# A change to a kernel

A Trainium2 kernel in raw Bass. Each change is traced through the code before it is run; then its result is given, and at the end why.

## The inputs

The reference program's inputs, by name, type and shape:

~~~text
x: float32 [16, 512, 512]
ctx_1024: float32 [16, 512, 512]
mask_BxS2_bk0: bool [16, 512]
L0_attn_Wq: float32 [512, 512]
L0_attn_Wk: float32 [512, 512]
L0_attn_Wv: float32 [512, 512]
L0_attn_Wp: float32 [512, 512]
L0_attn_bp: float32 [512]
L0_attn_conv_w: float32 [512, 3]
L0_attn_conv_b: float32 [512]
L0_xattn_rms_scale: float32 [512]
L0_xattn_q_w: float32 [4, 512, 128]
L0_xattn_kv_w: float32 [2, 1, 512, 128]
L0_xattn_out_w: float32 [4, 128, 512]
L0_ffn_wf: float32 [512, 512]
L0_ffn_uf: float32 [512, 512]
L0_ffn_bf: float32 [512]
L0_ffn_wi: float32 [512, 512]
L0_ffn_ui: float32 [512, 512]
L0_ffn_bi: float32 [512]
L0_ffn_wc: float32 [512, 512]
L0_ffn_uc: float32 [512, 512]
L0_ffn_bc: float32 [512]
L0_ffn_wo: float32 [512, 512]
L0_ffn_uo: float32 [512, 512]
L0_ffn_bo: float32 [512]
L0_ffn_in_c: float32 [512]
~~~

## The kernel

This version passes the check below. Parts that the changes do not touch are left out, as marked.

~~~python
import math
from contextlib import ExitStack
import numpy as np
import concourse.bass as bass
from concourse import mybir
F32 = mybir.dt.float32
F32R = mybir.dt.float32r
U8 = mybir.dt.uint8
ALU = mybir.AluOpType
ACT = mybir.ActivationFunctionType
P = 128
class Scope(ExitStack):
# ... lines 13 to 22 left out
        self.sem, self.per, self.unit = nc.alloc_semaphore(name), per, unit
        ctx.semaphores.append(self.sem)
    def upto(self, b, k=None):
        k = self.per - 1 if k is None else k
        return (b * self.per + k + 1) * self.unit
class Ring:
# ... lines 29 to 31 left out
    def bank(self, n):
        return self.banks[n % len(self.banks)]
    def freed(self, s, n):
        for back in range(len(self.banks), 2 * len(self.frees), len(self.banks)):
            steps, prev = divmod(n - back, len(self.frees))
            event, k, lag = self.frees[prev]
            b = s + (steps - lag)
            if 0 <= b < self.batches:
                return event.sem, event.upto(b, k)
        return None
class Rota:
    def __init__(self, banks, frees, batches):
        self.banks, self.frees, self.batches = banks, frees, batches
    def bank(self, s, n):
        return self.banks[(s * len(self.frees) + n) % len(self.banks)]
    def freed(self, s, n):
        before = s * len(self.frees) + n - len(self.banks)
        while before >= -len(self.frees):
            step, job = divmod(before, len(self.frees))
            event, k, lag = self.frees[job]
            if 0 <= step - lag < self.batches:
                return event.sem, event.upto(step - lag, k)
            before -= len(self.banks)
        return None
class Item:
    def __init__(self, b, par):
        self.b, self.par = b, par
def pipeline(B, step, unroll=2):
# ... lines 60 to 64 left out
def pipeline3(B, step, unroll=2):
# ... lines 66 to 68 left out
def following(new, B, ahead=1):
# ... lines 70 to 84 left out
class Place:
    def __init__(self, nc, start):
        self.nc, self.offset = nc, start
    def tile(self, name, shape, dtype=F32):
        made = self.nc.alloc_sbuf_tensor_at(name, shape, dtype, offset=self.offset)
        self.offset += -(-math.prod(shape[1:]) * mybir.dt.size(dtype) // 32) * 32
        return made
    def split(self, name, shape):
        return Split(self.tile(name + "_hi", shape, F32R), self.tile(name + "_lo", shape, F32R))
def interleaved(row, c, chunks):
    return row.rearrange("p (m c) -> p c m", c=chunks)[:, c]
class Loader:
    def __init__(self, nc, ctx, tag, jobs, stages, chunks, ident, depth=2, spread=()):
        self.depth, self.spread = depth, spread
        self.jobs, self.stages, self.C, self.ident = jobs, stages, chunks, ident
# ... lines 100 to 105 left out
    def turn(self, pe, i, c, bank):
# ... lines 107 to 110 left out
        for o in range(self.C):
            raw = self.stages[i % len(self.stages)]
            part = interleaved(raw[:, o, :], c, self.C) if i in self.spread else raw[:, o, c * P:(c + 1) * P]
            mm = pe.transpose(bank[:, o * P:(o + 1) * P], part, self.ident[:, :])
# ... lines 115 to 121 left out
class Kernel:
    def __init__(self, nc, io, out, scratch1, scratch2):
        self.nc, self.io, self.out, self.x1, self.x2 = nc, io, out, scratch1, scratch2
        self.B, self.S, self.D = io["x"].shape
        self.C = self.D // P
        self.T = self.S // P
        self.place = Place(nc, -(-nc.sbuf_base // 32) * 32)
    def sb(self, ctx, name, shape, dtype=F32):
        return self.place.tile(name, shape, dtype)
# ... lines 131 to 134 left out
    def load_weights(self, tag, jobs, stage, first, rms_scale=None):
        nc, C, D = self.nc, self.C, self.D
        with Scope(self.nc) as ctx:
# ... lines 138 to 163 left out
            def _(pe):
                for i, (kind, parts, n, w) in enumerate(jobs):
# ... lines 166 to 168 left out
                    for c in range(C):
# ... lines 170 to 172 left out
                        for o in range(C):
                            mm = pe.transpose(banks[c][:, o * P:(o + 1) * P],
                                              stage[i % len(stage)][:, o, c * P:(c + 1) * P], self.ident[:, :])
# ... lines 176 to 194 left out
            def _(dve):
                first["dve"](dve)
                if rms_scale is not None:
                    dve.wait_ge(scale_in.sem, scale_in.upto(0))
                    dve.tensor_scalar(scale[:, :], scale[:, :], 1.0, None, ALU.add).then_inc(scale_one.sem, scale_one.unit)
# ... lines 200 to 230 left out
    def norm_variance(self, dve, N, b, kept=None):
# ... lines 232 to 237 left out
        dve.tensor_scalar(N.var_eps[:, :], mv[:, :, 1], 1e-5, None, ALU.add).then_inc(N.moments.sem, N.moments.unit)
# ... lines 239 to 249 left out
    def turn(self, pe, bank, src, c):
        for t in range(self.T):
            mm = pe.transpose(bank[:, t * P:(t + 1) * P], src[:, t, c * P:(c + 1) * P], self.ident[:, :])
        return mm
    def turn_interleaved(self, pe, bank, src, c):
        for t in range(self.T):
            mm = pe.transpose(bank[:, t * P:(t + 1) * P], interleaved(src[:, t, :], c, self.C), self.ident[:, :])
        return mm
    def shuffle(self, sp, to, src, event):
        for q in range(4):
            for r in range(4):
                sp.dma_start(to[32 * q:32 * (q + 1), :, r * P:(r + 1) * P],
                             src[32 * r:32 * (r + 1), :, q * P:(q + 1) * P]).then_inc(event.sem, event.unit)
    def turn_squares(self, dve, to, src, c):
        blocks = src[:, :, :].rearrange("p t (n c) -> p c (t n)", c=self.C)[:, c]
        return dve.transpose(to[:, c, :], blocks)
    def token_rows(self, dram, b):
        return dram[b, :, :].rearrange("(t p) d -> p t d", p=P)
    def constants(self, ctx):
        nc = self.nc
        self.ident = self.sb(ctx, "ident", [P, P])
        self.minus_half = self.sb(ctx, "minus_half", [P, 4])
        with Scope(self.nc) as c:
# ... lines 273 to 275 left out
            def _(pool):
                pool.memset(self.minus_half[:, :], -0.5)
                pool.memset(self.ident[:, :], 0.0).then_inc(zero.sem, zero.unit)
                pool.wait_ge(zero.sem, zero.upto(0))
                pool.affine_select(out=self.ident[:, :], in_=self.ident[:, :], compare_op=ALU.not_equal,
                                   fill=1.0, base=0, pattern=[[-1, P]], channel_multiplier=1)
    def phase_a(self, ctx):
        nc, io, B, C, T, D, S = self.nc, self.io, self.B, self.C, self.T, self.D, self.S
        HEADS = 16
        HD = D // HEADS
        HC = P // HD
        KVW = P + HC
        BLOCKS, IN_BANK = C * T, 3
        GROUPS = -(-BLOCKS // IN_BANK)
        blocks_of = lambda g: range(IN_BANK * g, min(IN_BANK * (g + 1), BLOCKS))
        with ExitStack() as held:
            sb = lambda n, s, d=F32: self.sb(ctx, f"a_{n}", s, d)
# ... lines 293 to 299 stand in the diff
            local0 = sb("local0", [P, C, S])
            xT = self.split(ctx, "a_xT", [P, C, S])
            local = [local0, sb("local1", [P, C, S])]
            v1 = sb("v1", [P, T, C, KVW])
            kv = sb("kv", [P, C, KVW])
            rden = sb("rden", [P, BLOCKS, HC])
            elu = sb("elu", [P, 2, D])
            self.place = Place(nc, self.base + 1024 * 152)
            z_sum = [sb(f"z_sum{i}", [P, S]) for i in range(2)]
# ... lines 309 to 317 stand in the diff
            N = self.norm_events(ctx, "a_ln")
            params = ev("params", 3, 16)
            first_in = [ev(f"first_in{t}", 1, 16) for t in range(T - 1)] + [N.loaded]
            built = ev("built", 6)
            shuffled, squared = ev("shuffled", 16, 16), ev("squared", C)
            xT_ps, xT_hi, xT_lo = ev("xT_ps", C), ev("xT_hi", C), ev("xT_lo", C)
            tap1, tap0, tap2 = ev("tap1", C), ev("tap0", C), ev("tap2", C)
# ... lines 325 to 331 stand in the diff
            self.a_x1, self.a_stored = x1_sb, stored
            def load(sp, b):
                if b == 1:
                    sp.wait_ge(xT_ps.sem, xT_ps.upto(0))
                if b >= 2:
                    sp.wait_ge(shuffled.sem, shuffled.upto(b - 2))
                sp.dma_start(x[:, :, :], self.token_rows(io["x"], b)).then_inc(N.loaded.sem, N.loaded.unit)
            def shuffle(sp, b):
                sp.wait_ge(N.normed.sem, N.normed.upto(b))
                if b >= 2:
                    sp.wait_ge(squared.sem, squared.upto(b - 2))
                self.shuffle(sp, x_shuffled, x, shuffled)
            def first_loads(sp):
                for t in range(T):
# ... lines 346 to 348 left out
                with nc.allow_non_contiguous_dma(reason="small parameters, once"):
                    sp.dma_start(conv_w[:, :, :], io["L0_attn_conv_w"].rearrange("(p c) k -> p c k", p=P)).then_inc(params.sem, params.unit)
                    sp.dma_start(conv_b[:, :], io["L0_attn_conv_b"].rearrange("(p c) -> p c", p=P)).then_inc(params.sem, params.unit)
                    sp.dma_start(bp[:, :], io["L0_attn_bp"].rearrange("(a n) -> a n", a=1).to_broadcast([P, D])).then_inc(params.sem, params.unit)
                raw.load(sp, WQ)
                raw.load(sp, WP)
            def first_masks(pool):
                keep = lambda ap, base, pattern, mult: pool.affine_select(
                    out=ap, in_=ap, compare_op=ALU.is_ge, fill=0.0, base=base, pattern=pattern, channel_multiplier=mult)
# ... lines 358 to 366 left out
                keep(own_head, HD - 1, [[0, 2], [HD, HC]], -1).then_inc(built.sem, built.unit)
                self.norm_power(pool, N, 0)
            def first_norm(dve):
                for t in range(T):
                    dve.wait_ge(first_in[t].sem, first_in[t].upto(0))
                    dve.bn_stats(N.st[:, t, :], x[:, t, :]).then_inc(N.moments.sem, N.moments.unit)
                self.norm_variance(dve, N, 0)
                self.norm_apply(dve, N, 0, x, N.scale, N.rstd)
            raw = Loader(nc, ctx, "aw", [(io[f"L0_attn_{n}"], w[n]) for n in ("Wk", "Wv", "Wq", "Wp")], (k, res, local[1], raw_p), C, self.ident, 3, spread=(0, 1, 2, 3))
            first = Rota(self.banks(held, "a_p", 5),
                         [(elu_out, t, 0) for t in range(T)] + [(v_sb, t, 0) for t in range(T)] + [(elu_out, T + c, 0) for c in range(C)]
                         + [(kv_sb, g, 0) for g in range(2)], B)
            K, V, Q, KV = 0, T, 2 * T, 2 * T + C
# ... lines 380 to 387 stand in the diff
                first_loads(sp)
                def step(new, old):
                    if following(new, B):
                        load(sp, new.b + 1)
                    if old:
                        if old.b >= 1:
                            sp.wait_ge(stored.sem, stored.upto(old.b - 1))
# ... lines 395 to 407 stand in the diff
                        self.b_load_x(sp, 0)
                        sp.wait_ge(z_f.sem, z_f.upto(B - 2))
                        self.b_load_query_weight(sp)
                        sp.wait_ge(kq_ps.sem, kq_ps.upto(B - 1))
                        self.b_load_memory_weight(sp)
                        sp.wait_ge(kv_ps.sem, kv_ps.upto(B - 1))
                        self.b_load_tables(sp)
                    if new and old:
                        sp.wait_ge(x1_sb.sem, x1_sb.upto(old.b))
                        sp.dma_start(self.token_rows(self.x1, old.b), res[:, :, :]).then_inc(stored.sem, stored.unit)
                pipeline(B, step)
            def store_last(sp):
                sp.wait_ge(x1_sb.sem, x1_sb.upto(B - 1))
                sp.dma_start(self.token_rows(self.x1, B - 1), res[:, :, :]).then_inc(stored.sem, stored.unit)
            self.a_store_last = store_last
            def gpsimd(pool):
# ... lines 424 to 426 left out
                def step(new, old):
# ... lines 428 to 431 left out
                    if old:
                        pool.wait_ge(res_in.sem, res_in.upto(old.b))
                        for t in range(T):
                            pool.tensor_tensor(res[:, t, :], res[:, t, :], bp[:, :], ALU.add).then_inc(res_bp.sem, res_bp.unit)
# ... lines 436 to 438 left out
            def scalar(act):
                def step(new, old):
# ... lines 441 to 461 left out
                    def z_high(c):
                        act.wait_ge(z_f.sem, z_f.upto(old.b, c))
# ... lines 464 to 466 left out
                        act.activation(z.high[:, c, :], z_sum[c % 2][:, :], ACT.Copy).then_inc(z_hi.sem, z_hi.unit)
# ... lines 468 to 515 left out
                def tokens_high(b, c):
                    if b == 0:
                        act.wait_ge(xT_ps.sem, xT_ps.upto(0, c))
                    else:
                        act.wait_ge(squared.sem, squared.upto(b - 1, c))
# ... lines 521 to 523 left out
                def middle_tap(b, c):
                    if b == 0:
                        act.wait_ge(xT_lo.sem, xT_lo.upto(b, c))
                    act.activation(local[b % 2][:, c, :], turned(b, c), ACT.Identity,
# ... lines 528 to 542 left out
            def residual(dve, b, t):
                dve.wait_ge(res_bp.sem, res_bp.upto(b, t))
                dve.wait_ge(out_ps.sem, out_ps.upto(b, t))
                dve.tensor_tensor(res[:, t, :], second.bank(b + 1, OUT + t)[:, :], res[:, t, :], ALU.add).then_inc(x1_sb.sem, x1_sb.unit)
            self.a_last_residual = lambda dve, t: residual(dve, B - 1, t)
            def vector(dve):
                first_norm(dve)
                def step(new, old):
# ... lines 551 to 554 left out
                    def elu_back(u):
# ... lines 556 to 559 left out
                                if new.b >= 1:
                                    dve.wait_ge(kv_ps.sem, kv_ps.upto(new.b - 1))
                            dst = k[:, u, :]
                        else:
                            if u == T and new.b >= 1:
                                dve.wait_ge(att_ps.sem, att_ps.upto(new.b - 1))
                            dst = q[:, u - T, :]
                        dve.scalar_tensor_tensor(out=dst, in0=bank[:, :], scalar=0.0, in1=elu[:, u % 2, :],
                                                            op0=ALU.max, op1=ALU.add).then_inc(elu_out.sem, elu_out.unit)
                    def attend(g):
                        n, blocks = len(blocks_of(g)), slice(blocks_of(g)[0], blocks_of(g)[-1] + 1)
                        bank = second.bank(s, ATT + g)[:, 0:n * KVW].rearrange("p (i e) -> p i e", i=n)
                        dve.wait_ge(att_ps.sem, att_ps.upto(old.b, g))
                        dve.tensor_scalar(rden[:, blocks, :], bank[:, :, P:KVW], 1e-6, None, ALU.max).then_inc(rden_sb.sem, rden_sb.unit)
# ... lines 574 to 583 stand in the diff
                        attend(0)
                    after = new.b + 1 if following(new, B) else None
                    if new:
                        elu_back(0)
                        weight_low(WV, 0)
                    if old is None:
                        outer_taps(0, 2)
                    if old:
                        attend(1)
                        attend(2)
                        attend(3)
                    if new:
                        elu_back(1)
                        weight_low(WV, 2)
# ... lines 598 to 610 left out
                        self.norm_tile(dve, N, after, x, 3)
                        self.norm_variance(dve, N, after)
                    if new is None:
                        for c in range(C):
                            self.b_memory_low(dve, c)
                    if new:
                        elu_back(3)
                        weight_low(WQ, 2)
                    if after:
                        self.norm_apply(dve, N, after, x, N.scale, N.rstd)
                    if new:
                        weight_low(WP, 0)
                        weight_low(WP, 2)
                    if old:
# ... lines 625 to 636 stand in the diff
                    if after:
                        dve.wait_ge(shuffled.sem, shuffled.upto(after - 1))
                        for c in range(C):
                            self.turn_squares(dve, turned_f, x_shuffled, c).then_inc(squared.sem, squared.unit)
                    if new is None:
                        self.b_normalise(dve)
                    if new:
                        for c in range(C):
                            elu_back(T + c)
                            if new.b == B - 1 and c == 1:
                                self.b_query_scale(dve)
                                self.b_norm_tile(dve, 0)
                                self.b_norm_tile(dve, 1)
                            if new.b == B - 1 and c == 2:
# ... lines 651 to 679 left out
                def outer_taps(b, c):
                    dve.wait_ge(tap1.sem, tap1.upto(b, c))
                    row, loc = turned(b, c), local[b % 2]
                    dve.scalar_tensor_tensor(out=loc[:, c, 1:S], in0=row[:, 0:S - 1], scalar=conv_w[:, c, 0:1],
                                                     in1=loc[:, c, 1:S], op0=ALU.mult, op1=ALU.add).then_inc(tap0.sem, tap0.unit)
                    dve.wait_ge(tap0.sem, tap0.upto(b, c))
                    dve.scalar_tensor_tensor(out=loc[:, c, 0:S - 1], in0=row[:, 1:S], scalar=conv_w[:, c, 2:3],
                                                     in1=loc[:, c, 0:S - 1], op0=ALU.mult, op1=ALU.add).then_inc(tap2.sem, tap2.unit)
# ... lines 688 to 699 left out
            def output(pe, b, t):
                if freed := second.freed(b + 1, OUT + t):
                    pe.wait_ge(*freed)
                bank = second.bank(b + 1, OUT + t)
# ... lines 704 to 709 left out
            def tensor(pe):
                pe.wait_ge(built.sem, built.upto(0))
                def step(new, old):
                    s = new.b if new else old.b + 1
                    def turn_weight(i, c):
                        if old is None:
                            raw.turn(pe, i, c, raw_bank(i, c))
                            raw.turn(pe, i, c + 1, raw_bank(i, c + 1))
                    def attend(t):
                        for c in range(C):
                            g, i = divmod(t * C + c, IN_BANK)
                            if t == 0 and c == 0:
                                if old.b == 0:
                                    pe.wait_ge(raw.split_lo.sem, raw.split_lo.upto(WP))
                                pe.wait_ge(elu_out.sem, elu_out.upto(old.b))
                                pe.wait_ge(kv_sb.sem, kv_sb.upto(old.b))
                            if i == 0 and (freed := second.freed(s, ATT + g)):
                                pe.wait_ge(*freed)
# ... lines 728 to 741 stand in the diff
                            if t:
                                self.b_turn_memory(pe, t - 1)
                        self.b_turn_memory(pe, C - 1)
                    if new:
                        for t in range(T):
                            if old:
                                attend(t)
                            if freed := first.freed(s, K + t):
                                pe.wait_ge(*freed)
                            if s == 0 and t >= 1:
                                pe.wait_ge(tap2.sem, tap2.upto(0, t - 1))
                            bank = first.bank(s, K + t)
                            for c in range(C):
# ... lines 755 to 757 left out
                            mm.then_inc(kq_ps.sem, kq_ps.unit)
                            turn_weight((WV, WQ)[t // 2], 2 * (t % 2))
                    for c in range(C):
                        if new:
                            t = c
                            if old is None and t == 0:
                                pe.wait_ge(raw.split_lo.sem, raw.split_lo.upto(WV))
                            if freed := first.freed(s, V + t):
                                pe.wait_ge(*freed)
                            if s == 0 and t == 0:
                                pe.wait_ge(tap2.sem, tap2.upto(0, C - 1))
                            bank = first.bank(s, V + t)
                            for i in range(C):
                                mm = product(pe, bank[:, :], xT[:, i, t * P:(t + 1) * P], w["Wv"][:, i, :], i == 0, i == C - 1)
# ... lines 772 to 779 stand in the diff
                        for o in range(C):
                            if freed := first.freed(s, Q + o):
                                pe.wait_ge(*freed)
                            bank = first.bank(s, Q + o)
                            for c in range(C):
                                mm = product(pe, bank[:, :], w["Wq"][:, c, o * P:(o + 1) * P], xT[:, c, :], c == 0, c == C - 1)
                            mm.then_inc(kq_ps.sem, kq_ps.unit)
                    if new:
                        pe.wait_ge(v_sb.sem, v_sb.upto(new.b))
                        pe.wait_ge(elu_out.sem, elu_out.upto(new.b, T - 1))
                        for g in range(2):
                            if freed := first.freed(s, KV + g):
                                pe.wait_ge(*freed)
                            bank = first.bank(s, KV + g)
# ... lines 794 to 816 left out
    def phase_b(self, ctx):
        nc, io, B, C, T, D, S = self.nc, self.io, self.B, self.C, self.T, self.D, self.S
        H, _, HD = io["L0_xattn_q_w"].shape
        BIG = 2.0 ** 100
        HALF = HD // 2
        J = H * T
        SLOTS = 4
        with ExitStack() as held:
            sb = lambda n, s, d=F32: self.sb(ctx, f"b_{n}", s, d)
            ev = lambda n, per=1, unit=1: Event(ctx, nc, f"b_{n}", per, unit)
            qw = self.split(ctx, "b_qw", [P, C, H * HD])
            kvw = self.split(ctx, "b_kvw", [P, C, 2 * HD])
            nT = self.split(ctx, "b_nT", [P, C, S])
            x = sb("x", [P, T, D])
            q = self.split(ctx, "b_q", [P, H, S])
            p = [self.split(ctx, f"b_p{i}", [P, T, S]) for i in range(2)]
            mem = sb("mem", [P, T, D])
            rope = sb("rope", [P, 4, S])
            soft = sb("soft", [P, SLOTS, S])
            ow = self.split(ctx, "b_ow", [P, H, D])
            k = [self.split(ctx, f"b_k{i}", [P, S]) for i in range(2)]
            v = [self.split(ctx, f"b_v{i}", [P, T, HD]) for i in range(2)]
            enc = self.split(ctx, "b_enc", [P, H, S])
            res = sb("res", [P, T, D])
            cos_q, sin_q = sb("cos_q", [P, S]), sb("sin_q", [P, S])
# ... lines 842 to 848 stand in the diff
            minus_top, row_sum, one_in_sum = sb("minus_top", [P, SLOTS]), sb("row_sum", [P, SLOTS]), sb("one_in_sum", [P, SLOTS])
            sumsq, mem_ms, mem_scale = sb("sumsq", [P, T]), sb("mem_ms", [P, T]), sb("mem_scale", [P, T])
            one_in_d, rms_eps = sb("one_in_d", [P, T]), sb("rms_eps", [P, T])
            n_sq, n_rms, n_scale = sb("n_sq", [P, T]), sb("n_rms", [P, T]), sb("n_scale", [P, T])
            N = self.norm_events(ctx, "b_ln")
# ... lines 854 to 860 stand in the diff
            qw_in, kvw_in, ow_in = ev("qw_in", H, 16), ev("kvw_in", 2, 16), ev("ow_in", 1, 16)
            w_hi, w_lo = ev("w_hi", 3 * C), ev("w_lo", 3 * C)
            QW, KVW, OW = 0, C, 2 * C
            mem_in, sq, ms, mem_n = ev("mem_in", 1, 16), ev("sq", T), ev("ms", 3), ev("mem_n", T)
            nscale = ev("nscale", 5)
            memT_ps, memT_hi, memT_lo = ev("memT_ps", C), ev("memT_hi", C), ev("memT_lo", C)
            kv_ps, v_hi, v_lo = ev("kv_ps", 2), ev("v_hi", 2), ev("v_lo", 2)
            k_rope = ev("k_rope", 8)
            kT_ps, k_hi, k_lo = ev("kT_ps"), ev("k_hi"), ev("k_lo")
            xT_ps, xT_hi, xT_lo = ev("xT_ps", C), ev("xT_hi", C), ev("xT_lo", C)
            q_ps, q_cos, q_swapped, q_sin, q_rope = ev("q_ps", H), ev("q_cos", H), ev("q_swapped", 2 * H), ev("q_sin", H), ev("q_rope", H)
            q_hi, q_lo = ev("q_hi", H), ev("q_lo", H)
            mask_in, mask_f = ev("mask_in", 1, 16), ev("mask_f")
            logit_ps, top_sb, p_exp, sum_one, p_norm = ev("logit_ps", J), ev("top_sb", J), ev("p_exp", J), ev("sum_one", J), ev("p_norm", J)
            pT_ps, p_hi, p_lo = ev("pT_ps", J), ev("p_hi", J), ev("p_lo", J)
            enc_ps, enc_hi, enc_lo = ev("enc_ps", H), ev("enc_hi", H), ev("enc_lo", H)
# ... lines 877 to 886 left out
            def load_mask(sp, b):
# ... lines 888 to 891 left out
                sp.dma_start(mask_u8[b % 2][:, :], io["mask_BxS2_bk0"][b, :].rearrange("(a s) -> a s", a=1).to_broadcast([P, S])).then_inc(mask_in.sem, mask_in.unit)
            def mem_power(pool, b):
# ... lines 894 to 896 left out
                pool.tensor_tensor(mem_ms[:, :], mem_ms[:, :], rms_eps[:, :], ALU.add).then_inc(ms.sem, ms.unit)
# ... lines 898 to 901 left out
            def x_power(pool, b):
# ... lines 903 to 908 left out
                pool.tensor_tensor(n_sq[:, :], n_rms[:, :], rms_eps[:, :], ALU.add).then_inc(nscale.sem, nscale.unit)
# ... lines 910 to 930 left out
            def load_query_weight(sp):
                for h in range(H):
# ... lines 933 to 937 left out
            def load_output_weight(sp):
                sp.dma_start(raw_ow[:, :, :], io["L0_xattn_out_w"].rearrange("n h d -> h n d")).then_inc(ow_in.sem, ow_in.unit)
# ... lines 940 to 943 left out
            def constants(pool):
                pool.memset(one_in_d[:, :], 1.0 / D)
# ... lines 946 to 956 left out
            def output_weight_high(act, h):
                if h == 0:
                    act.wait_ge(ow_in.sem, ow_in.upto(0))
                act.activation(ow.high[:, h, :], raw_ow[:, h, :], ACT.Copy).then_inc(w_hi.sem, w_hi.unit)
            def query_scale(dve):
                dve.wait_ge(scale_in.sem, scale_in.upto(0))
                dve.tensor_scalar(rms_one[:, :], rms_scale[:, :], 1.0, None, ALU.add).then_inc(scale_one.sem, scale_one.unit)
# ... lines 964 to 973 left out
            def output_weight_low(dve, h):
                dve.wait_ge(w_hi.sem, w_hi.upto(0, OW + h))
                dve.tensor_tensor(ow.low[:, h, :], raw_ow[:, h, :], ow[:, h, :].high_f32(), ALU.subtract).then_inc(w_lo.sem, w_lo.unit)
# ... lines 977 to 989 left out
            KV, TOKENS, OUT, KT = 0, 2, 3, 2 + 2 * T
            Q, MEM = KT + 1, KT + 1 + H
# ... lines 992 to 994 left out
            jobs += [(k_lo, 0, 0)] + [(q_cos, h, 0) for h in range(H)] + [(memT_lo, c, -1) for c in range(C)]
# ... lines 996 to 1009 left out
            def turn_memory(pe, s, b, c):
                if freed := turns.freed(s, MEM + c):
                    pe.wait_ge(*freed)
# ... lines 1013 to 1025 left out
            def tile(b, j):
                return (b * J + j) % SLOTS
# ... lines 1028 to 1106 left out
            def scalar(act):
                def step(s, new, old, fin):
# ... lines 1109 to 1126 left out
                    def values_high(g):
# ... lines 1128 to 1130 left out
                        act.activation(v[new.par].high[:, 2 * g:2 * g + 2, :],
# ... lines 1132 to 1138 left out
                    def keys_high():
# ... lines 1140 to 1142 left out
                        act.activation(k[new.par].high[:, :], turns.bank(s, KT)[:, :], ACT.Copy).then_inc(k_hi.sem, k_hi.unit)
# ... lines 1144 to 1228 left out
            def vector(dve):
                dve.wait_ge(params.sem, params.upto(0))
                def step(s, new, old, fin):
# ... lines 1232 to 1235 left out
                    def masked(b, j):
# ... lines 1237 to 1243 left out
                        dve.tensor_tensor_reduce(out=soft[:, at, :], in0=logit_banks[j % 2][:, :], in1=mask_row[b % 2][:, :],
                                                 scale=-1.0, scalar=3e38, op0=ALU.add, op1=ALU.min,
# ... lines 1246 to 1255 left out
                    def residual(t):
# ... lines 1257 to 1259 left out
                        dve.tensor_tensor(res[:, t, :], turns.bank(s, OUT + 2 * t)[:, :], res[:, t, :], ALU.add).then_inc(x2_sb.sem, x2_sb.unit)
# ... lines 1261 to 1263 left out
                    def keys(g):
# ... lines 1265 to 1267 left out
                        dve.tensor_tensor(v[new.par].low[:, tiles, :], bank[:, :, HD:2 * HD], v[new.par][:, tiles, :].high_f32(), ALU.subtract).then_inc(v_lo.sem, v_lo.unit)
# ... lines 1269 to 1275 left out
                        dve.tensor_tensor(k_f[:, tiles, :], k_f[:, tiles, :], swap, ALU.add).then_inc(k_rope.sem, k_rope.unit)
                    def keys_low():
                        dve.wait_ge(k_hi.sem, k_hi.upto(new.b))
                        dve.tensor_tensor(k[new.par].low[:, :], turns.bank(s, KT)[:, :], k[new.par][:, :].high_f32(), ALU.subtract).then_inc(k_lo.sem, k_lo.unit)
                    def mask():
# ... lines 1281 to 1283 left out
                        dve.tensor_scalar(mask_row[new.par][:, :], mask_u8[new.par][:, :], -1.0, BIG, ALU.add, ALU.mult).then_inc(mask_f.sem, mask_f.unit)
# ... lines 1285 to 1289 left out
                    def query_add(b, h):
                        dve.wait_ge(q_sin.sem, q_sin.upto(b, h))
                        dve.wait_ge(q_cos.sem, q_cos.upto(b, h))
                        dve.tensor_tensor(rope[:, h % 2, :], rope[:, h % 2, :], rope[:, 2 + h % 2, :], ALU.add).then_inc(q_rope.sem, q_rope.unit)
                    after = new.b + 1 if following(new, B) else None
                    for j in range(J):
# ... lines 1296 to 1374 left out
                        if s == B and j == 14:
# ... lines 1376 to 1378 left out
                            for c in range(C):
                                dve.tensor_scalar(self.c_start_f[:, c, :], self.c_start_f[:, c, :], self.c_in[:, c:c + 1], None,
                                                  ALU.add).then_inc(self.c_start_one.sem, self.c_start_one.unit)
# ... lines 1382 to 1394 left out
            def tensor(pe):
                def step(s, new, old, fin):
                    def bank_of(n):
                        if freed := turns.freed(s, n):
                            pe.wait_ge(*freed)
# ... lines 1400 to 1409 left out
                    def turn_p(j):
# ... lines 1411 to 1413 left out
                        for i in range(T):
                            mm = pe.transpose(pT_bank[:, i * P:(i + 1) * P], soft[:, tile(old.b, j), i * P:(i + 1) * P], self.ident[:, :])
                        mm.then_inc(pT_ps.sem, pT_ps.unit)
                    def encode(item, h, keys=range(T)):
# ... lines 1418 to 1422 left out
                        for i in keys:
                            mm = product(pe, enc_bank[:, :], v[item.par][:, i, :], p[h % 2][:, i, :], i == 0, i == T - 1)
# ... lines 1425 to 1442 left out
                    def out(t):
                        bank = bank_of(OUT + 2 * t)
# ... lines 1445 to 1448 left out
                        for h in range(H):
                            mm = product(pe, bank[:, :], enc[:, h, t * P:(t + 1) * P], ow[:, h, :], h == 0, h == H - 1)
                        mm.then_inc(out_ps.sem, out_ps.unit)
                    def turn_keys():
                        bank = bank_of(KT)
                        pe.wait_ge(k_rope.sem, k_rope.upto(new.b))
                        for t in range(T):
                            mm = pe.transpose(bank[:, t * P:(t + 1) * P], k_f[:, t, :], self.ident[:, :])
# ... lines 1457 to 1464 left out
                    for j in range(J):
# ... lines 1466 to 1503 left out
                        for i, c, bank in gate_weight(s, j) or ():
                            if (i, c) in ((0, 0), (0, 1), (4, 0), (4, 1)):
                                if freed := turns.freed(s, 2 * c):
                                    pe.wait_ge(*freed)
# ... lines 1508 to 1521 left out
    def phase_c(self, ctx):
        nc, io, B, C, T, D, S = self.nc, self.io, self.B, self.C, self.T, self.D, self.S
        GATES = "icf"
        with ExitStack() as held:
# ... lines 1526 to 1533 left out
            self.place = Place(nc, self.base + 1024 * 200)
# ... lines 1535 to 1562 left out
            def sync(sp):
                def step(new, old):
# ... lines 1565 to 1570 left out
                    if new and new.b == B - 1:
                        sp.wait_ge(turned_stored.sem, turned_stored.upto(B - 2))
                        out_w.load(sp, 1)
                        sp.dma_start(self.d_bo[:, :], io["L0_ffn_bo"].rearrange("(a n) -> a n", a=1).to_broadcast([P, D])).then_inc(self.d_bo_in.sem, self.d_bo_in.unit)
# ... lines 1575 to 1582 left out
            def scalar(act):
                def step(new, old):
# ... lines 1585 to 1590 left out
                    def split_new(j):
                        act.wait_ge(c_new.sem, c_new.upto(old.b, j))
                        act.activation(state[old.par].high[:, j, :], c_f[:, j, :], ACT.Copy).then_inc(c_hi.sem, c_hi.unit)
# ... lines 1594 to 1625 left out
            def vector(dve):
# ... lines 1627 to 1629 left out
                for c in range(C):
                    dve.tensor_scalar(c_f[:, c, :], c_f[:, c, :], c_in[:, c:c + 1], None, ALU.add).then_inc(start_f.sem, start_f.unit)
                dve.wait_ge(start_f.sem, start_f.upto(0))
                self.c_start_column(dve, 2, start_bank)
                def step(new, old):
# ... lines 1635 to 1639 left out
                    def update(j):
# ... lines 1641 to 1647 left out
                        dve.tensor_tensor(c_f[:, j, :], slot[0][:, :], slot[2][:, :], ALU.add).then_inc(c_new.sem, c_new.unit)
# ... lines 1649 to 1651 left out
                    def split_new(j):
                        dve.wait_ge(c_hi.sem, c_hi.upto(old.b, j))
                        dve.tensor_tensor(state[old.par].low[:, j, :], c_f[:, j, :], state[old.par][:, j, :].high_f32(), ALU.subtract).then_inc(c_lo.sem, c_lo.unit)
# ... lines 1655 to 1686 left out
            def tensor(pe):
                def step(new, old):
                    def part(j, weights, source, begins, ends):
                        for i, g in enumerate(GATES):
                            n = 3 * j + i
                            freed = gating.freed(old.b, n) if begins else None
                            if freed:
                                pe.wait_ge(*freed)
# ... lines 1695 to 1725 left out
                    def turn_output(i, first):
                        for c in (first, first + 1):
                            freed = turning.freed(B, c) if (i, first) == (0, 0) else None
                            if freed:
                                pe.wait_ge(*freed)
# ... lines 1731 to 1737 left out
                    else:
                        pe.wait_ge(xT_lo.sem, xT_lo.upto(old.b))
                        part(0, w, nT[old.par], True, False)
# ... lines 1741 to 1743 left out
                        part(0, u, state[1 - old.par], False, True)
                        if new is None:
                            turn_output(0, 2)
                        for j in range(1, C):
                            part(j, w, nT[old.par], True, False)
                            if new is None and j == 1:
                                turn_output(1, 0)
                            part(j, u, state[1 - old.par], False, True)
# ... lines 1752 to 1755 left out
    def phase_d(self, ctx):
        nc, io, B, C, T, D, S = self.nc, self.io, self.B, self.C, self.T, self.D, self.S
        X = 4
        with ExitStack() as held:
# ... lines 1760 to 1763 left out
            x = [sb(f"x{i}", [P, T, D]) for i in range(X)]
            self.place = Place(nc, self.base + 1024 * 48)
            turned = [sb("turned0", [P, C, S])] + self.d_turned[1:]
            nT = [self.d_nT0, self.split(ctx, "d_nT1", [P, C, S])]
            base = sb("base", [P, T, D])
            y = sb("y", [P, 2, D])
# ... lines 1770 to 1794 left out
            def sync(sp):
# ... lines 1796 to 1798 left out
                def step(new, old):
# ... lines 1800 to 1803 left out
                    if old and old.b < B - 1:
                        sp.wait_ge(out_sb.sem, out_sb.upto(old.b))
                        sp.dma_start(self.token_rows(self.out, old.b), x[old.par][:, :, :]).then_inc(stored.sem, stored.unit)
                    if old and old.b == B - 1:
                        for t in range(T):
                            sp.wait_ge(out_sb.sem, out_sb.upto(old.b, t))
                            sp.dma_start(self.token_rows(self.out, old.b)[:, t, :], x[old.par][:, t, :]).then_inc(stored.sem, stored.unit)
                pipeline(B, step, X)
                sp.wait_ge(stored.sem, stored.upto(B - 2 + T))
            def gpsimd(pool):
                def step(new, old):
                    if old and old.b < B - 1:
                        pool.wait_ge(rest_in.sem, rest_in.upto(old.b))
                        for t in range(T):
                            pool.wait_ge(y_tanh.sem, y_tanh.upto(old.b, t))
                            pool.tensor_tensor(x[old.par][:, t, :], x[old.par][:, t, :], y[:, t % 2, :], ALU.add).then_inc(out_sb.sem, out_sb.unit)
                pipeline(B, step, X)
            def scalar(act):
                def step(new, old):
                    for c in range(C):
                        if new and new.b >= 1:
# ... lines 1825 to 1830 left out
                            act.activation(nT[new.par % 2].high[:, c, :], turned[new.b % 3][:, c, :], ACT.Copy).then_inc(xT_hi.sem, xT_hi.unit)
# ... lines 1832 to 1836 left out
            def vector(dve):
                def add_bias():
                    dve.wait_ge(bo_in.sem, bo_in.upto(0))
                    for t in range(T):
                        dve.wait_ge(base_ps.sem, base_ps.upto(0, t))
                        dve.tensor_tensor(base[:, t, :], starting[t][:, :], bo[:, :], ALU.add).then_inc(base_sb.sem, base_sb.unit)
                    dve.wait_ge(base_sb.sem, base_sb.upto(0))
                def step(new, old):
                    if old and old.b == 0:
                        add_bias()
                    def low(c):
                        dve.wait_ge(xT_hi.sem, xT_hi.upto(new.b, c))
                        dve.tensor_tensor(nT[new.par % 2].low[:, c, :], turned[new.b % 3][:, c, :],
                                          nT[new.par % 2][:, c, :].high_f32(), ALU.subtract).then_inc(xT_lo.sem, xT_lo.unit)
                    def add_base(t):
# ... lines 1852 to 1854 left out
                        dve.tensor_tensor(y[:, t % 2, :], output.banks[t][:, :], base[:, t, :], ALU.add).then_inc(y_sb.sem, y_sb.unit)
                    def add_tokens(t):
# ... lines 1857 to 1859 left out
                        dve.tensor_tensor(x[old.par][:, t, :], x[old.par][:, t, :], y[:, t % 2, :], ALU.add).then_inc(out_sb.sem, out_sb.unit)
# ... lines 1861 to 1872 left out
            def tensor(pe):
                def take_over(event, item, k):
                    pe.wait_ge(event.sem, event.upto(item, k))
                def output_tile(b, t):
                    if b == 0:
                        take_over(*output_from[t])
                    if freed := output.freed(b, t):
                        pe.wait_ge(*freed)
# ... lines 1881 to 1901 left out
    def plan(self, ctx):
        nc, io, B, C, T, D, S = self.nc, self.io, self.B, self.C, self.T, self.D, self.S
        GATES = "icf"
        self.base = self.place.offset
        at = lambda kb: Place(nc, self.base + 1024 * kb)
        weights = at(0)
        self.c_w = {g: weights.split(f"c_w{g}", [P, C, D]) for g in GATES}
        self.c_u = {g: weights.split(f"c_u{g}", [P, C, D]) for g in GATES}
        raw = at(96)
        self.raw = [raw.tile(f"raw{i}", [P, C, D]) for i in range(2)]
        self.c_x = at(176).tile("c_x", [P, T, D])
# ... lines 1913 to 1919 left out
        self.d_wo = at(136).split("d_wo", [P, C, D])
        self.d_uo = Split(at(96).tile("d_uo_hi", [P, C, D], F32R), at(176).tile("d_uo_lo", [P, C, D], F32R))
        self.d_n0 = at(104).tile("d_n0", [P, T, D])
# ... lines 1923 to 1925 left out
        self.place = at(204)
# ... lines 1927 to 1931 left out
        ev = lambda n, per=1, unit=1: Event(ctx, nc, f"c_{n}", per, unit)
# ... lines 1933 to 1936 left out
        self.d_bo = self.sb(ctx, "d_bo", [P, D])
# ... lines 1938 to 1940 left out
        self.small = self.place.offset
        loader = lambda tag, jobs: Loader(nc, ctx, tag, jobs, self.raw, C, self.ident)
        self.c_loader = loader("cw", [(io[f"L0_ffn_{k}{g}"], t[g]) for k, t in (("w", self.c_w), ("u", self.c_u)) for g in GATES])
        self.d_loader = loader("dw", [(io["L0_ffn_wo"], self.d_wo), (io["L0_ffn_uo"], self.d_uo)])
    def run(self):
        with Scope(self.nc) as ctx:
            self.constants(ctx)
            self.plan(ctx)
            self.place = Place(self.nc, self.base)
            a = self.phase_a(ctx)
            self.place = Place(self.nc, self.base)
            b = self.phase_b(ctx)
            self.place = Place(self.nc, self.base + 1024 * 152)
            c = self.phase_c(ctx)
            self.place = Place(self.nc, self.base)
# ... lines 1956 to 1993 left out
    def c_turn(self, pe, b, c):
        if c == 0:
            pe.wait_ge(self.c_norm.normed.sem, self.c_norm.normed.upto(b))
        if freed := self.c_turning.freed(b, c):
            pe.wait_ge(*freed)
# ... lines 1999 to 2015 left out
    def c_start_column(self, dve, i, bank):
        diagonal = self.ident[:, :].rearrange("p (a n) -> p a n", a=1).to_broadcast([P, self.C, P])
# ... lines 2018 to 2020 left out
        dve.tensor_reduce(self.c_start_bias[:, i, :], self.c_diagonal[:, :, :], mybir.AxisListType.X, ALU.add).then_inc(self.c_start_sb.sem, self.c_start_sb.unit)
        dve.wait_ge(self.c_start_sb.sem, self.c_start_sb.upto(0, 3 * i + 1))
        dve.tensor_tensor(self.c_start_bias[:, i, :], self.c_start_bias[:, i, :], self.c_bias[:, i, :], ALU.add).then_inc(self.c_start_sb.sem, self.c_start_sb.unit)
# ... lines 2024 to 2029 left out
def tables(T, S, H):
    f32 = np.float32
    timescale = f32(10000.0) ** (f32(2.0 / H) * np.arange(H // 2, dtype=f32))
    angle = lambda start, n: (np.arange(start, start + n, dtype=f32)[:, None] / timescale).astype(f32)
    aq, ak, scale = angle(S, T).T, angle(0, S), f32(H ** -0.5)
# ... lines 2035 to 2041 left out
def kernel(**inputs):
# ... lines 2043 to 2046 left out
    B, S, D = inputs["x"].shape
    arrays.update({f"in_{n}": np.ascontiguousarray(t, np.float32)
                   for n, t in tables(S, inputs["ctx_1024"].shape[1], inputs["L0_xattn_q_w"].shape[2]).items()})
    io = {n[3:]: nc.dram_tensor(n, a.shape, mybir.dt.from_np(a.dtype), kind="ExternalInput").ap() for n, a in arrays.items()}
    out = nc.dram_tensor("out", (B, S, D), F32, kind="ExternalOutput").ap()
    x1, x2 = (nc.dram_tensor(n, (B, S, D), F32, kind="Internal").ap() for n in ("x1", "x2"))
    Kernel(nc, io, out, x1, x2).run()
    return run_bass_kernel_spmd(nc, [arrays], core_ids=[0]).results[0]["out"]
~~~

## The check

Each version is built for the chip and then run in the instruction-level simulator with its race detector on. The run must end, and the outputs must be finite and agree with the reference within bounds. A version can fail by a data race, a semaphore race, a deadlock, NaN or inf, wrong values, a read of memory that it has not written, or a refusal by the build. The simulator fills memory that was never written with NaN and refuses most reads of bytes that still belong to an earlier tile. The race detector takes semaphore waits and drains, with what follows from them, as order. Queue order serves between TensorE's matmuls and transposes, except in the row-tile case below; on another engine it does not order a compute instruction's write after an earlier compute instruction's read, whatever the distance. It also counts as data races, when nothing orders them, two engines on one PSUM bank and 32-partition quadrant, reads included; two matmuls from different row tiles of one tiling mode into one bank and quadrant; and two Pool instructions in which different Q7 cores both read or both write the same 16 partitions, the cores being counted from each operand's start partition. A wait on an engine's compute instruction covers its earlier compute instructions. Most reads of SBUF or PSUM bytes last written under another tensor's name are refused, padding included.

## Change 1, to the kernel above

~~~diff
--- before.py
+++ after.py
@@ -293,7 +293,7 @@
             ev = lambda n, per=1, unit=1: Event(ctx, nc, f"a_{n}", per, unit)
             w = {n: self.split(ctx, f"a_{n}", [P, C, D]) for n in ("Wq", "Wk", "Wv", "Wp")}
             q = sb("q", [P, C, S])
-            att = sb("att", [P, BLOCKS, P])
+            att = sb("att", [P, T, D])
             raw_p = Place(nc, self.place.offset).tile("a_raw_p", [P, C, D])
             z = self.split(ctx, "a_z", [P, C, S])
             x = sb("x", [P, T, D])
@@ -309,9 +309,11 @@
             bp = sb("bp", [P, D])
             x_shuffled = sb("x_shuffled", [P, T, D])
             turned_f = Place(nc, self.base + 1024 * 196).tile("a_turned_f", [P, C, S])
+            att_shuffled = Place(nc, self.base + 1024 * 184).tile("a_att_shuffled", [P, T, D])
             self.place = Place(nc, self.base + 1024 * 168)
             res = sb("res", [P, T, D])
             k = sb("k", [P, T, D])
+            self.place = Place(nc, self.base + 1024 * 166)
             kv_mask = sb("kv_mask", [P, 2, KVW])
             conv_w = sb("conv_w", [P, C, 3])
             conv_b = sb("conv_b", [P, C])
@@ -325,7 +327,8 @@
             kq_ps, v_ps = ev("kq_ps", T + C), ev("v_ps", T)
             elu_exp, elu_out = ev("elu_exp", 2 * (T + C)), ev("elu_out", T + C)
             v_sb, kv_ps, kv_sb = ev("v_sb", T), ev("kv_ps", 2), ev("kv_sb", 2)
-            att_ps, rden_sb, att_sb, attT_ps = ev("att_ps", GROUPS), ev("rden_sb", 2 * GROUPS), ev("att_sb", GROUPS), ev("attT_ps", C)
+            att_ps, rden_sb, att_sb = ev("att_ps", GROUPS), ev("rden_sb", 2 * GROUPS), ev("att_sb", GROUPS)
+            att_moved, attT = ev("att_moved", 16, 16), ev("attT", C)
             z_f, z_hi, z_lo = ev("z_f", C), ev("z_hi", C), ev("z_lo", C)
             out_ps, res_bp, x1_sb = ev("out_ps", T), ev("res_bp", T), ev("x1_sb", T)
             res_in, stored = ev("res_in", 1, 16), ev("stored", 1, 16)
@@ -380,8 +383,8 @@
             start_bank = lambda c: first.banks[c + 1]
             kq_bank = lambda s, u: first.bank(s, K + u if u < T else Q + u - T)
             second = Rota(self.banks(held, "a_r", 3),
-                          [(att_sb, g, 1) for g in range(GROUPS)] + [(z_f, c, 1) for c in range(C)] + [(x1_sb, t, 1) for t in range(T)], B)
-            ATT, TURNED, OUT = 0, GROUPS, GROUPS + C
+                          [(att_sb, g, 1) for g in range(GROUPS)] + [(x1_sb, t, 1) for t in range(T)], B)
+            ATT, OUT = 0, GROUPS
             raw_bank = lambda i, c: second.banks[(C * i + c) % 3]
             WK, WV, WQ, WP = range(4)
             def sync(sp):
@@ -395,13 +398,19 @@
                         else:
                             sp.wait_ge(raw.turned.sem, raw.turned.upto(WV))
                         sp.dma_start(res[:, :, :], self.token_rows(io["x"], old.b)).then_inc(res_in.sem, res_in.unit)
+                    if old:
+                        sp.wait_ge(att_sb.sem, att_sb.upto(old.b))
+                        if old.b >= 1:
+                            sp.wait_ge(attT.sem, attT.upto(old.b - 1))
+                        self.shuffle(sp, att_shuffled, att, att_moved)
                     if following(new, B):
                         shuffle(sp, new.b + 1)
                     if new and new.b == B - 1:
                         sp.wait_ge(shuffled.sem, shuffled.upto(B - 2))
                         self.b_load_mem(sp, 0)
+                        sp.wait_ge(tap2.sem, tap2.upto(B - 1))
                         self.b_load_scale(sp)
-                        sp.wait_ge(tap2.sem, tap2.upto(B - 1))
+                        sp.wait_ge(squared.sem, squared.upto(B - 2))
                         self.b_load_output_weight(sp)
                         sp.wait_ge(stored.sem, stored.upto(0))
                         sp.wait_ge(v_ps.sem, v_ps.upto(B - 1))
@@ -574,10 +583,10 @@
                         dve.wait_ge(rden_sb.sem, rden_sb.upto(old.b, 2 * g))
                         dve.reciprocal(rden[:, blocks, :], rden[:, blocks, :]).then_inc(rden_sb.sem, rden_sb.unit)
                         if g == 0 and old.b >= 1:
-                            dve.wait_ge(attT_ps.sem, attT_ps.upto(old.b - 1))
+                            dve.wait_ge(att_moved.sem, att_moved.upto(old.b - 1))
                         dve.wait_ge(rden_sb.sem, rden_sb.upto(old.b, 2 * g + 1))
                         heads = lambda ap: ap.rearrange("p i (h e) -> p i h e", h=HC)
-                        dve.tensor_tensor(heads(att[:, blocks, :]), heads(bank[:, :, 0:P]),
+                        dve.tensor_tensor(heads(att[:, :, :].rearrange("p t (c n) -> p (t c) n", c=C)[:, blocks, :]), heads(bank[:, :, 0:P]),
                                           rden[:, blocks, :].unsqueeze(3).broadcast_to([P, n, HC, HD]), ALU.mult).then_inc(att_sb.sem, att_sb.unit)
                     s = new.b if new else old.b + 1
                     if old:
@@ -625,12 +634,15 @@
                         def z_low(c):
                             dve.wait_ge(z_hi.sem, z_hi.upto(old.b, c))
                             dve.tensor_tensor(z.low[:, c, :], z_sum[c % 2][:, :], z[:, c, :].high_f32(), ALU.subtract).then_inc(z_lo.sem, z_lo.unit)
+                        dve.wait_ge(att_moved.sem, att_moved.upto(old.b))
                         for c in range(C):
-                            dve.wait_ge(attT_ps.sem, attT_ps.upto(old.b, c))
-                            dve.wait_ge(tap2.sem, tap2.upto(old.b, c))
                             if c >= 2 or old.b >= 1:
                                 dve.wait_ge(z_lo.sem, z_lo.upto(*divmod(old.b * C + c - 2, C)))
-                            dve.tensor_tensor(z_sum[c % 2][:, :], second.bank(s, TURNED + c)[:, :], local[old.par][:, c, :], ALU.add).then_inc(z_f.sem, z_f.unit)
+                            squares = att_shuffled[:, :, :].rearrange("p t (n c) -> p c (t n)", c=C)[:, c]
+                            dve.transpose(z_sum[c % 2][:, :], squares).then_inc(attT.sem, attT.unit)
+                            dve.wait_ge(attT.sem, attT.upto(old.b, c))
+                            dve.wait_ge(tap2.sem, tap2.upto(old.b, c))
+                            dve.tensor_tensor(z_sum[c % 2][:, :], z_sum[c % 2][:, :], local[old.par][:, c, :], ALU.add).then_inc(z_f.sem, z_f.unit)
                             if c >= 1:
                                 z_low(c - 1)
                         z_low(C - 1)
@@ -728,14 +740,6 @@
                             mm = pe.matmul(second.bank(s, ATT + g)[:, i * KVW:(i + 1) * KVW], q[:, c, t * P:(t + 1) * P], kv[:, c, :], start=True, stop=True)
                             if t * C + c == blocks_of(g)[-1]:
                                 mm.then_inc(att_ps.sem, att_ps.unit)
-                    def turn_att(c):
-                        if freed := second.freed(s, TURNED + c):
-                            pe.wait_ge(*freed)
-                        pe.wait_ge(att_sb.sem, att_sb.upto(old.b))
-                        for t in range(T):
-                            heads = att[:, t * C:(t + 1) * C, :].rearrange("p c n -> p (c n)")
-                            mm = pe.transpose(second.bank(s, TURNED + c)[:, t * P:(t + 1) * P], interleaved(heads, c, C), self.ident[:, :])
-                        mm.then_inc(attT_ps.sem, attT_ps.unit)
                     if new is None:
                         for t in range(T):
                             attend(t)
@@ -772,8 +776,6 @@
                             mm.then_inc(v_ps.sem, v_ps.unit)
                             if t < 2:
                                 turn_weight(WP, 2 * t)
-                        if old:
-                            turn_att(c)
                     if new:
                         if old is None:
                             pe.wait_ge(raw.split_lo.sem, raw.split_lo.upto(WQ))
@@ -842,7 +844,8 @@
             cos_k, sin_k = sb("cos_k", [P, T, HD]), sb("sin_k", [P, T, HD])
             k_swap = sb("k_swap", [P, S])
             k_f = sb("k_f", [P, T, HD])
-            mask_u8 = [sb(f"mask_u8{i}", [P, S], U8) for i in range(2)]
+            mask_place = Place(nc, self.base + 1024 * 196)
+            mask_u8 = [mask_place.tile(f"b_mask_u8{i}", [P, S], U8) for i in range(2)]
             mask_row = [sb(f"mask_row{i}", [P, S]) for i in range(2)]
             unused_sq = [sb(f"unused_sq{i}", [P, D], mybir.dt.bfloat16) for i in range(2)]
             carrier = sb("carrier", [P, SLOTS])
@@ -854,7 +857,7 @@
             rms_scale, rms_one = sb("rms_scale", [P, C]), sb("rms_one", [P, C])
             self.place = Place(nc, self.base + 1024 * 104)
             raw_qw, raw_kvw = sb("raw_qw", [P, C, H * HD]), sb("raw_kvw", [P, C, 2 * HD])
-            raw_ow = Place(nc, self.base + 1024 * 196).tile("b_raw_ow", [P, H, D])
+            raw_ow = Place(nc, self.base + 1024 * 160).tile("b_raw_ow", [P, H, D])
             params = ev("params", 4, 16)
             built = ev("built")
             scale_in, scale_one = ev("scale_in", 1, 16), ev("scale_one")
~~~

### Trace

1. The hunks in order.
- `att` becomes `[P, T, D]`, the same bytes as `[P, BLOCKS, P]`.
- `att_shuffled` is placed at base+184 KiB. The place moves to 166 KiB before `kv_mask`, `conv_w`, `conv_b` and what follows.
- `attT_ps` goes; `att_moved` (16 increments of 16) and `attT` (C) arrive.
- `second` loses its C transpose jobs.
- SP shuffles `att` each `old`. Before `b_load_output_weight` it waits for `tap2` and `squared`.
- `attend` on DVE waits for `att_moved` and writes `att` through a view.
- The `z_sum` loop transposes on DVE.
- `turn_att` and its call go from PE.
- Phase b: `mask_u8` moves to 196 KiB and `raw_ow` from 196 to 160 KiB.

2. Sizes. `shuffle` covers 4 by 4 blocks of P, so D = 512 and C = 4. `(WV, WQ)[t // 2]` gives T = 4, S = 512. BLOCKS = 16, GROUPS = 6, HD = 32, HC = 4, KVW = 132. In phase b, `j == 14` within J = H*T needs H of at least 4.

3. `att` view. `"p t (c n) -> p (t c) n"` gives 16 blocks of 128, in the order t*C+c that `attend` on PE uses. Group 0 covers blocks 0 to 2, group 5 block 15. The values land where the old layout put them.

4. Does the DVE transpose give the same result as PE did? `shuffle` swaps the 32-partition groups with the 128-column groups. The `(n c) -> c (t n)` view then gives 512 columns, transposed as 32x32 blocks, which is the VectorE transpose the Trainium skill describes. For column d = 128q + 4m + c, source row 32r + i goes to partition 32q + m, column t*128 + 32r + i. The old PE path put column 4(32q + m) + c on partition 32q + m: equal.

5. Handshakes. SP waits for `att_sb.upto(old.b)` before reading `att`, and for `attT.upto(old.b - 1)` before rewriting `att_shuffled`. DVE waits for `att_moved.upto(old.b - 1)` before rewriting `att`, and `att_moved.upto(old.b)`, 256 per batch, before the transpose. `z_sum[c % 2]` is rewritten only after `z_lo` of two columns earlier, and `z_low` itself waits for `z_hi`, so ACT's read is done. The in-place add waits for `attT.upto(old.b, c)`. These close.

6. Could SP's new wait lock up? Step 1 needs `att_sb(0)` before `shuffle(sp, 2)`. `att_sb` comes from PE's `attend`, interleaved with K, and DVE's groups; `load(sp, new.b + 1)` and `res` were issued before it. No printed wait among them needs the later x shuffle.

7. `second` now has 10 jobs on 3 banks. At s = 1, group 0, `before` = 7, then 4, 1, -2, -5, -8; each yields step - lag below 0, so `freed` is None. The bank's earlier weight transposes are covered by `raw.split_lo.upto(WP)` at `old.b == 0`. At s = 2, `before` = 17 is x1_sb job 7, step 1 minus lag 1, batch 0: a real wait. `turn_att`'s removed waits went with its bank and its reads.

8. Space in phase a. `z_sum` starts at 152 KiB and takes 4, `bp` 2 (156 to 158), `x_shuffled` 8 (158 to 166). From 166, `kv_mask` is 2*132*4 = 1056 bytes, `conv_w` 64 and `conv_b` 32 after padding. `res` is 168 to 176, `k` 176 to 184, `att_shuffled` 184 to 192, `turned_f` 196 to 204. Among these tiles nothing collides, though what `norm_events` allocates is left out.

9. Phase b's stack: `qw` 16 KiB, `kvw` 8, `nT` 16, `x` 8, `q` 16, `p` 32, `mem` 8, `rope` 8, `soft` 8, `ow` 16, `k` 8, `v` 8 reach 152; `enc` 168; `res` 176; the tables 184; `k_f` ends at 188, `mask_row` at 192, `unused_sq` at 194. The small tiles follow, so `rms_scale` lands in a phase-a gap. `mask_u8` occupies 196 to 197, under the old `turned_f`; its load's waits (lines 888 to 891) are left out.

10. `raw_ow` is `[P, H, D]`, 4*512*4 = 8192 bytes, at 160 to 168 KiB. It lies over most of `x_shuffled` and over all 1056 bytes of `kv_mask` plus `conv_w` and `conv_b`. The load runs during phase a, at `new.b == B - 1`. Which waits guard each? `squared.upto(B - 2)` covers the last reads of `x_shuffled` (squares of batches 1 to B-1 are counted 0 to B-2). `tap2.upto(B - 1)` covers `conv_w`. For `kv_mask` the question stays open.

11. When is `kv_mask` last used? The K-V product of batch B-1 is made in this very step. On PE, `kv_ps` group 1 is job 13 of `first`; with 5 banks its `freed` is job 8, Q's `elu_out` T+0. That is DVE's `elu_back(T + 0)`, issued after the `turn_squares` point. The taps of `new.b` read `turned_f`, which `turn_squares` overwrites there with only a `shuffled` wait, so the code must place them earlier. Hence `tap2(B - 1)` can be reached while the second KV product has not begun. `squared(B - 2)` was reached a step earlier.

12. Does another SP wait cover it? Earlier ones this step are for `att_sb(B - 2)`, `attT(B - 3)`, `shuffled(B - 2)` and `stored`; all concern older batches. `kv_ps.upto(B - 1)` is waited for only later, before `b_load_tables`, and even it would show the product, not its masking. `load_output_weight` opens with `sp.dma_start(raw_ow[:, :, :], ...)` and no wait. The masking line producing `kv_sb` is left out, but a per-batch `[P, 2, KVW]` mask has that one evident use, and `kv` is rebuilt each batch.

13. So the DMA writes the bytes of `kv_mask` with nothing ordering it after batch B-1's masking read. If the DMA lands first, that read finds bytes under `b_raw_ow`. Later, `raw_ow` also shares 160 to 168 with `enc`'s low half, whose order against the weight split is in left-out lines.

14. Weighing: the attention path is sound. The fault is the placement of `raw_ow` over `kv_mask`, its load not ordered after the mask's last use on any schedule. A refused read under another name is the alternative, depending on the DMA's landing time. The forecast is a data race.

Verdict before the run: it fails with a data race (chance of passing: 10 in 100).

### Result

The version read memory that it had not written, or went out of bounds.

~~~text
RuntimeError: Attempt to read data for sbuf tensor a_kv_mask_163 (id: 86) accessed memory that's potentially conflicting with
  - b_raw_ow_233 (line 89, 
~~~

## Trying a fix

Step 13 found this fault: the message's `a_kv_mask_163` is read after `b_raw_ow_233`, at 160 to 168 KiB, has been written over its 166 KiB start. Id 86 belongs to the mask; line 89 belongs to the cut `b_raw_ow_233` entry. Separate bytes remove the overlap.

~~~diff
--- before.py
+++ after.py
@@ -315,5 +315,5 @@
             k = sb("k", [P, T, D])
             self.place = Place(nc, self.base + 1024 * 166)
-            kv_mask = sb("kv_mask", [P, 2, KVW])
+            kv_mask = Place(nc, self.base + 1024 * 196 - 4 * 2 * KVW).tile("a_kv_mask", [P, 2, KVW])
             conv_w = sb("conv_w", [P, C, 3])
             conv_b = sb("conv_b", [P, C])
~~~

`kv_mask` takes the 1056 bytes that end at 196 KiB, between `att_shuffled` and `turned_f`, and no wait is added. Phase b's small tiles must end within 992 bytes of 194 KiB; the printed ones take 448 and the norm tiles likely under 400. `conv_w` and `conv_b` stay below `raw_ow`, covered by `tap2`. The order of `enc` low after the weight split, which rests on left-out lines, is the larger risk; passing is more likely than not. Chance of passing: 70 in 100.

The patched version passed the check.

The run confirms that separate bytes for `kv_mask` suffice in the simulator; the patched version was not run on a chip. The patch cures the fault, adds no wait and gives up nothing of the change. The forecast's "likely under 400" for the norm tiles guesses at left-out lines. `raw_ow` still overlaps `x_shuffled`, `conv_w`, `conv_b` and `enc`, and any tile that `norm_events` places behind `conv_b` below 168 KiB; the lines that would show the last, and the order against `enc`, are left out. Another place to mend is `raw_ow` itself: 2 KiB lower, at 158 KiB, it would lie on `x_shuffled` alone among the printed tiles of phase a, but in phase b it would reach the high half of `enc` too.

## Why change 1 failed

The deciding rule is the check's: most reads of SBUF or PSUM bytes last written under another tensor's name are refused. The last printed waits before the DMA into `raw_ow` are `tap2.upto(B - 1)` and `squared.upto(B - 2)`, and neither these nor SP's earlier printed waits order it after the mask's last use; the masking line is left out, so which read was refused is likely, not shown. Before the change, `raw_ow` lay at 196 KiB on `turned_f`, behind the `tap2` wait, and `kv_mask` followed `k` at 184 KiB.

A chip could read weights in place of the mask: no printed wait keeps the weight DMA off the mask before its last use, and the Trainium skill's SBUF page says DMA and engine accesses go through separate ports (not run).

The trace in hindsight. Steps 10 to 13 reached the real pair: `raw_ow` over `kv_mask`, with no wait that holds the load until the mask's last use. Step 14 went wrong in the ranking. It made the refused read "the alternative, depending on the DMA's landing time" and put the race first because the missing order holds on every schedule. It did not check whether a wait orders the mask's read after the DMA.

Step 11 already held part of the evidence. `tap2.upto(B - 1)` can release the DMA while the second KV product still waits at `first.freed(s, KV + g)` for job 8, the `elu_out` of the first Q tile; the mask's use likely comes after that product. The write could therefore land before the read, and the check says most such reads are refused.

Step 12 also erred in saying that the earlier waits all concern older batches: the first shuffle counted is batch 1's, so `shuffled.upto(B - 2)` is the shuffle of batch B-1. That shuffle comes before the batch's KV product, so it does not order the DMA after the mask's read, and the conclusion stands.

Step 13 also left `raw_ow` against `enc` open. The patched version keeps `raw_ow` at 160 to 168 KiB, over the low half of `enc`, and it passes the check.

To carry over. When a prefetch buffer of the next phase, or a tensor that it may cover, is moved, list every tensor of the current phase in the buffer's byte range and see that the waits before the load cover each one's last use, read or write. Where they do not, the check can report a race, or refuse a remaining read if waits order it after the load; a chip can read the wrong bytes.
